# A change to a kernel

A Trainium2 kernel in raw Bass. Each change is traced through the code before it is run; then its result is given, and at the end why.

## The inputs

From the reference program:

~~~python
kernel_name = 'mk_adj_resnorm_d2_adj_r2_98bf58'
~~~

The reference program's inputs, by name, type and shape:

~~~text
x: float32 [4096, 128]
adj: float32 [4096, 4096]
L0_gnn_W: float32 [128, 128]
L0_gnn_attn_src: float32 [8, 16]
L0_gnn_attn_dst: float32 [8, 16]
L0_gnn_edge_W: float32 [8, 1]
L0_gnn_edge_b: float32 [8]
L0_gnn_fuse_W: float32 [128, 128]
L0_gnn_fuse_b: float32 [128]
L0_gnn_ln_g: float32 [128]
L0_gnn_ln_b: float32 [128]
L1_gnn_H_v: float32 [128, 1]
~~~

## The kernel

This version passes the check below. Lines that stand in the diff are not repeated here, as marked.

~~~python
from contextlib import ExitStack
import concourse.bass as bass
# ... lines 3 to 8 stand in the diff
RMAX = bass.bass_isa.ReduceOp.max
P = 128
N = 4096
F = 128
H = 8
D = F // H
HP = 32
HG = P // HP
NG = H // HG
NT = N // P
IB = 1024
NB = N // IB
HALF = 512
NH = IB // HALF
TB = IB // P
XW = 132
CH = 512
NC = N // CH
TC = CH // P
ALPHA = 0.2
# ... lines 29 to 68 stand in the diff
        d_max = sb("d_max", [P, H])
        d_top = sb("d_top", [P, H])
# ... lines 71 to 112 stand in the diff
        var_ready = sem("var_ready")
        std_ready = sem("std_ready")
# ... lines 115 to 129 stand in the diff
            sp.dma_start(w_sb[:, :], w).then_inc(consts_in, 16)
# ... lines 131 to 161 stand in the diff
                for q in range(2):
                    pool.wait_ge(hid_mm, tt * 2 + q + 1)
                    nc.gpsimd.tensor_copy(xT_tile[:, q, :], xT_all[:, bass.ds(tt * 2 * P + q * P, P)]).then_inc(xT_tile_ready, 1)
            pool.wait_ge(d_max_ready, 1)
            nc.gpsimd.partition_all_reduce(d_top[:, :], d_max[:, :], P, RMAX).then_inc(d_top_ready, 1)
            pool.wait_ge(score_max_ready, 1)
            nc.gpsimd.partition_all_reduce(score_top[:, 1:2], score_top[:, 0:1], P, RMAX).then_inc(score_top_ready, 1)
# ... lines 169 to 276 stand in the diff
            for n in range(3):
                if n == 2:
# ... lines 279 to 373 stand in the diff
                return v.unsqueeze(2).to_broadcast([P, NT, F])
            def row(n):
                return rows_sb[:, n, :].unsqueeze(1).to_broadcast([P, NT, F])
            def normalise(dst, n):
                link(nc.vector.tensor_reduce(stat[:, 0, :], tiles(y_all), AX.X, ALU.add))
                link(nc.vector.tensor_scalar(stat[:, 0, :], stat[:, 0, :], 1.0 / F, None, ALU.mult))
                link(nc.vector.tensor_tensor(tiles(y_all), tiles(y_all), wide(stat[:, 0, :]), ALU.subtract))
                link(nc.vector.tensor_tensor(sq_all, y_all, y_all, ALU.mult))
                link(nc.vector.tensor_reduce(stat[:, 1, :], tiles(sq_all), AX.X, ALU.add))
# ... lines 383 to 395 stand in the diff
            nc.vector.tensor_reduce(score_top[:, 0:1], stat[:, 4, :], AX.X, ALU.max).then_inc(score_max_ready, 1)
# ... lines 397 to 424 stand in the diff
    import concourse.bacc as bacc
    from concourse import mybir as _mybir
    from concourse.bass_utils import run_bass_kernel_spmd
    x, adj, w, fuse_w = (np.asarray(a) for a in (x, adj, L0_gnn_W, L0_gnn_fuse_W))
    adj_t = adj.T.reshape(NT, P, NB, IB).transpose(2, 0, 1, 3).reshape(NB * NT * P, IB)
    attn = np.zeros((F, 2 * H), x.dtype)
    for h in range(H):
        attn[h * D:(h + 1) * D, h] = np.asarray(L0_gnn_attn_src)[h]
        attn[h * D:(h + 1) * D, H + h] = np.asarray(L0_gnn_attn_dst)[h]
    fuse = np.zeros((HG, HP, NG, F), x.dtype)
    fuse[:, 0:D] = fuse_w.T.reshape(NG, HG, D, F).transpose(1, 2, 0, 3)
    select = np.zeros((P, P), x.dtype)
    for c in range(HG):
# ... lines 438 to 445 stand in the diff
    args.append(nc.dram_tensor("out", x.shape, _mybir.dt.from_np(x.dtype), kind="ExternalOutput").ap())
    gnn_kernel(nc, *args)
    return run_bass_kernel_spmd(nc, [arrays], core_ids=[0]).results[0]["out"]
~~~

## The check

Each version is built for the chip and then run in the instruction-level simulator with its race detector on. The run must end, and the outputs must be finite and agree with the reference within bounds. A version can fail by a data race, a semaphore race, a deadlock, NaN or inf, wrong values, a read of memory that it has not written, or a refusal by the build. The simulator fills memory that was never written with NaN and refuses most reads of bytes that still belong to an earlier tile. The race detector takes semaphore waits and drains, with what follows from them, as order. Queue order serves between TensorE's matmuls and transposes, except in the row-tile case below; on another engine it does not order a compute instruction's write after an earlier compute instruction's read, whatever the distance. It also counts as data races, when nothing orders them, two engines on one PSUM bank and 32-partition quadrant, reads included; two matmuls from different row tiles of one tiling mode into one bank and quadrant; and two Pool instructions in which different Q7 cores both read or both write the same 16 partitions, the cores being counted from each operand's start partition. A wait on an engine's compute instruction covers its earlier compute instructions. Most reads of SBUF or PSUM bytes last written under another tensor's name are refused, padding included.

## Change 1, to the kernel above

~~~diff
--- before.py
+++ after.py
@@ -3,6 +3,7 @@
 from concourse import mybir
 F32 = mybir.dt.float32
 U32 = mybir.dt.uint32
+F32R = mybir.dt.float32r
 ALU = mybir.AluOpType
 ACT = mybir.ActivationFunctionType
 AX = mybir.AxisListType
@@ -29,40 +30,56 @@
 EPS = 1e-5
 NO_EDGE = -float(2.0 ** 100)
 W_MIN = 1e-25
-def gnn_kernel(nc, xT, x, adjT, wT, w, attn, edge, fuse, rows, select, out):
+QR = HP + H
+RING = 8
+ES = 4
+CONSTS = 10
+AGG0 = 2 * NG
+SC0 = 2
+def gnn_kernel(nc, xT, x, adjT, wT, w, attn, edge, edge_col, fuse, rows, select, pick, ident, out):
+    z_rows = nc.dram_tensor("z_rows", [H, N], F32, kind="Internal").ap()
+    z_inv_rows = nc.dram_tensor("z_inv_rows", [H, N], F32, kind="Internal").ap()
     with ExitStack() as ctx:
         def sb(name, shape, dt=F32):
             return ctx.enter_context(nc.sbuf_tensor(name, shape, dt))
         def sem(name):
             return ctx.enter_context(nc.semaphore(name))
         adj_in = sb("adj_in", [P, 2, IB])
-        no_edge = sb("no_edge", [P, IB])
-        signed = sb("signed", [P, 2, 2 * IB])
-        low = sb("low", [P, 2, IB])
+        pos = sb("pos", [P, IB])
+        hi = sb("hi", [P, 2, 2 * IB], F32R)
+        lo = sb("lo", [P, 2, IB], F32R)
+        fifth = sb("fifth", [P, NT * XW])
+        fifth_v = fifth[:, 0:4 * IB].rearrange("p (q n) -> p q n", q=2)
+        x1 = fifth[:, :].rearrange("p (t c) -> p t c", c=XW)
         big = sb("big", [P, 2 * H * IB])
         weights = big[:, :].rearrange("p (s h n) -> p s h n", s=2, h=H)
         xT_all = big[:, 0:N]
+        pick_in = big[:, N:N + H * P].rearrange("p (h n) -> p h n", h=H)
+        q_all = big[0:QR, 2 * N:3 * N]
         y_all = big[:, 0:N]
         sq_all = big[:, N:2 * N]
         x_all = big[:, 2 * N:3 * N]
         e_all = big[:, 3 * N:4 * N].rearrange("p (s n) -> p s n", s=4)
-        s_rows = sb("s_rows", [P, H * IB])
-        x1 = s_rows[:, 0:NT * XW].rearrange("p (t c) -> p t c", c=XW)
+        q_rows = sb("q_rows", [P, N], F32R)
         hid = sb("hid", [P, NT * F])
         agg = sb("agg", [P, NG, N])
-        xT_blk = sb("xT_blk", [P, IB])
+        ring = agg[:, :, :].rearrange("p g (s n) -> p (g s) n", n=IB)
         xT_tile = sb("xT_tile", [P, 2, P])
         h_tile = sb("h_tile", [P, 2, H, HP])
         proj = sb("proj", [P, F + H])
         w_sb = sb("w_sb", [P, F])
         attn_sb = sb("attn_sb", [P, 2 * H])
-        src_dst = sb("src_dst", [P, 2 * H])
+        src_cols = sb("src_cols", [P, QR])
         edge_sb = sb("edge_sb", [P, 2, H])
+        col_sb = sb("col_sb", [QR, 2])
+        col_w = sb("col_w", [QR, 3])
         w_abs = sb("w_abs", [P, H])
         w_inv = sb("w_inv", [P, H])
-        s_scale = sb("s_scale", [P, H])
-        s_bias = sb("s_bias", [P, H])
-        w_sign = sb("w_sign", [1, H], U32)
+        w_sign = sb("w_sign", [P, H], U32)
+        w_sgn = sb("w_sgn", [P, H])
+        signed_id = sb("signed_id", [P, H, P], F32R)
+        pick_sb = sb("pick_sb", [P, H, P], F32R)
+        ident_sb = sb("ident_sb", [P, P])
         d_all = sb("d_all", [P, NT * H])
         up_bias = sb("up_bias", [P, NT * H])
         exp_bias = sb("exp_bias", [P, NT * H])
@@ -71,42 +88,53 @@
         fuse_sb = sb("fuse_sb", [P, NG, F])
         rows_sb = sb("rows_sb", [P, 4, F])
         sel_sb = sb("sel_sb", [P, P])
-        z_inv = no_edge[:, :].rearrange("p (g n) -> p g n", g=NG)
-        agg_n = low[:, 0, :].rearrange("p (g n) -> p g n", g=NG)
+        z_sb = sb("z_sb", [P, H * N // P])
         z1_fix = sb("z1_fix", [P, TB])
+        agg_n = adj_in
         stat = sb("stat", [P, 8, NT])
         score_top = sb("score_top", [P, 2])
         ps = ctx.enter_context(nc.psum_tensor("ps", [P, 8, HALF], F32))
         acc = ps[:, 0:NG * NH, :].rearrange("p (g b) n -> p g b n", b=NH)
+        z_ps = ps[:, NG * NH:8, :].rearrange("p (s b) n -> p s b n", b=NH)
         consts_in = sem("consts_in")
         xT_in = sem("xT_in")
-        xT_blk_in = sem("xT_blk_in")
-        xT_blk_free = sem("xT_blk_free")
         x_in = sem("x_in")
-        adj_in_sem = [sem("adj_in_even"), sem("adj_in_odd")]
+        adj_arrived = [sem(f"adj_arrived_{q}") for q in range(2)]
         adj_free = sem("adj_free")
         src_dst_mm = sem("src_dst_mm")
         proj_ready = sem("proj_ready")
         xT_tile_ready = sem("xT_tile_ready")
         hid_mm = sem("hid_mm")
+        hid_copied = sem("hid_copied")
         hid_ready = sem("hid_ready")
+        heads_ready = sem("heads_ready")
+        q_mm = sem("q_mm")
+        q_scaled = sem("q_scaled")
+        q_ready = sem("q_ready")
         vec = sem("vec")
         d_max_ready = sem("d_max_ready")
         d_top_ready = sem("d_top_ready")
         setup_ready = sem("setup_ready")
-        s_mm = sem("s_mm")
-        s_ready = sem("s_ready")
         h_tile_ready = sem("h_tile_ready")
         no_edge_ready = sem("no_edge_ready")
         pos_ready = sem("pos_ready")
-        neg_ready = sem("neg_ready")
-        low_ready = sem("low_ready")
+        hi_ready = sem("hi_ready")
+        abs_ready = sem("abs_ready")
+        lo_ready = sem("lo_ready")
+        fifth_ready = sem("fifth_ready")
+        fifth_neg_ready = sem("fifth_neg_ready")
+        z_mm = sem("z_mm")
         score_ready = sem("score_ready")
         weight_ready = sem("weight_ready")
         agg_mm = sem("agg_mm")
         agg_ready = sem("agg_ready")
         zeroed = sem("zeroed")
-        z_mm = sem("z_mm")
+        z_out = sem("z_out")
+        z_in = sem("z_in")
+        z_inv_ready = sem("z_inv_ready")
+        z_inv_out = sem("z_inv_out")
+        z_inv_in = sem("z_inv_in")
+        spread_mm = sem("spread_mm")
         agg_n_ready = sem("agg_n_ready")
         y_mm = sem("y_mm")
         y_ready = sem("y_ready")
@@ -115,15 +143,16 @@
         score_max_ready = sem("score_max_ready")
         score_top_ready = sem("score_top_ready")
         x1_ready = sem("x1_ready")
+        ring_arrived = [sem(f"ring_arrived_{q}") for q in range(RING)]
+        ring_free = sem("ring_free")
         e_raw = sem("e_raw")
         e_ready = sem("e_ready")
         l1_mm = sem("l1_mm")
+        l1_z = sem("l1_z")
         l1_out = sem("l1_out")
+        out_ready = sem("out_ready")
         stored = sem("stored")
-        vec_out = sem("vec_out")
-        half_ready = sem("half_ready")
-        z_inv_ready = sem("z_inv_ready")
-        z1_ready = sem("z1_ready")
+        STEPS = NB * NT
         block = ctx.enter_context(nc.Block())
         @block.sync
         def _(sp):
@@ -131,31 +160,44 @@
             sp.dma_start(attn_sb[:, :], attn).then_inc(consts_in, 16)
             sp.dma_start(proj[:, 0:F], wT).then_inc(consts_in, 16)
             sp.dma_start(edge_sb[:, :, :], edge.partition_broadcast(P)).then_inc(consts_in, 16)
+            sp.dma_start(col_sb[:, :], edge_col).then_inc(consts_in, 16)
             sp.dma_start(fuse_sb[:, :, :], fuse).then_inc(consts_in, 16)
             sp.dma_start(rows_sb[:, :, :], rows.partition_broadcast(P)).then_inc(consts_in, 16)
             sp.dma_start(sel_sb[:, :], select).then_inc(consts_in, 16)
+            sp.dma_start(ident_sb[:, :], ident).then_inc(consts_in, 16)
+            sp.dma_start(pick_in, pick).then_inc(consts_in, 16)
             sp.dma_start(xT_all, xT).then_inc(xT_in, 16)
-            with sp.Fori(0, NB) as ib:
-                sp.wait_ge(xT_blk_free, ib + 1)
-                sp.dma_start(xT_blk[:, :], xT[:, bass.ds(ib * IB, IB)]).then_inc(xT_blk_in, 16)
-                with sp.Fori(0, NT // 2) as jj:
-                    for q in range(2):
-                        k = ib * NT + jj * 2 + q
-                        sp.wait_ge(adj_free, k + 1)
-                        sp.dma_start(adj_in[:, q, :], adjT[bass.ds(k * P, P), :]).then_inc(adj_in_sem[q], 16)
-            sp.wait_ge(agg_mm, 2 + NB * NT)
+            with sp.Fori(0, STEPS // 2) as kk:
+                for q in range(2):
+                    sp.wait_ge(adj_free, kk * 2 + q + 1)
+                    sp.dma_start(adj_in[:, q, :], adjT[bass.ds(kk * 2 * P + q * P, P), :]).then_inc(adj_arrived[q], 16)
+            sp.wait_ge(adj_free, STEPS + 1)
+            sp.dma_start(adj_in[:, 0, :], adjT[0:P, :]).then_inc(adj_arrived[0], 16)
+            sp.wait_ge(agg_mm, AGG0 + NG * STEPS)
             sp.dma_start(x_all.rearrange("p (t f) -> p t f", f=F), x.rearrange("(t p) f -> p t f", p=P)).then_inc(x_in, 16)
-            with sp.Fori(0, NB * NT // 2) as kk:
-                for q in range(2):
-                    sp.wait_ge(adj_free, NB * NT + kk * 2 + q + 1)
-                    sp.dma_start(adj_in[:, q, :], adjT[bass.ds(kk * 2 * P + q * P, P), :]).then_inc(adj_in_sem[q], 16)
-            sp.wait_ge(vec_out, 1)
-            sp.dma_start(out.rearrange("(t p) f -> p t f", p=P), y_all.rearrange("p (t f) -> p t f", f=F)).then_inc(stored, 16)
+            sp.wait_ge(agg_ready, 1 + NB * NG * NH)
+            for g in range(NG):
+                sp.dma_start(z_rows[g * HG:(g + 1) * HG, :], agg[D:P:HP, g, :]).then_inc(z_out, 16)
+            sp.wait_ge(z_out, NG * 16)
+            sp.dma_start(z_sb[:, :], z_rows.rearrange("h (a b) -> (h a) b", b=H * N // P)).then_inc(z_in, 16)
+            sp.wait_ge(z_inv_ready, 1)
+            sp.dma_start(z_inv_rows.rearrange("h (a b) -> (h a) b", b=H * N // P), z_sb[:, :]).then_inc(z_inv_out, 16)
+            sp.wait_ge(z_inv_out, 16)
+            for g in range(NG):
+                sp.dma_start(agg[D:P:HP, g, :], z_inv_rows[g * HG:(g + 1) * HG, :]).then_inc(z_inv_in, 16)
+            sp.wait_ge(y_ready, 1 + NC)
+            with sp.Fori(0, STEPS // RING) as kk:
+                for q in range(RING):
+                    sp.wait_ge(ring_free, kk * RING + q + 1)
+                    sp.dma_start(ring[:, q, :], adjT[bass.ds(kk * (RING * P) + q * P, P), :]).then_inc(ring_arrived[q], 16)
+            sp.wait_ge(out_ready, 1)
+            sp.dma_start(out.rearrange("(t p) f -> p t f", p=P), sq_all.rearrange("p (t f) -> p t f", f=F)).then_inc(stored, 16)
             sp.wait_ge(stored, 16)
         @block.gpsimd
         def _(pool):
             nc.gpsimd.memset(h_tile[:, :, :, :], 0.0).then_inc(zeroed, 1)
-            pool.wait_ge(zeroed, 1)
+            nc.gpsimd.memset(src_cols[:, :], 0.0).then_inc(zeroed, 1)
+            pool.wait_ge(zeroed, 2)
             nc.gpsimd.memset(h_tile[:, :, :, D:D + 1], 1.0).then_inc(zeroed, 1)
             pool.wait_ge(xT_in, 16)
             with pool.Fori(0, NT // 2) as tt:
@@ -169,108 +211,140 @@
         @block.tensor
         def _(pe):
             pe.sem_inc(hid_mm, 2)
-            pe.sem_inc(xT_blk_free, 1)
-            pe.sem_inc(agg_mm, 2)
-            pe.wait_ge(consts_in, 7 * 16)
+            pe.sem_inc(agg_mm, AGG0)
+            pe.sem_inc(z_mm, H)
+            pe.sem_inc(y_mm, 1)
+            pe.sem_inc(l1_mm, ES)
+            pe.wait_ge(consts_in, CONSTS * 16)
             nc.tensor.matmul(ps[:, 0, 0:2 * H], w_sb[:, :], attn_sb[:, :], start=True, stop=True).then_inc(src_dst_mm, 1)
-            pe.wait_ge(proj_ready, 2)
+            pe.wait_ge(proj_ready, 3)
             with pe.Fori(0, NT // 2) as tt:
                 for q in range(2):
                     pe.wait_ge(xT_tile_ready, tt * 2 + q + 1)
                     pe.wait_ge(hid_ready, tt * 2 + q + 1)
                     nc.tensor.matmul(ps[:, q, 0:F + H], xT_tile[:, q, :], proj[:, :], start=True, stop=True).then_inc(hid_mm, 1)
+            for c in range(N // HALF):
+                if c >= 4:
+                    pe.wait_ge(q_scaled, c - 3)
+                nc.tensor.matmul(ps[0:QR, 4 + c % 4, :], src_cols[:, :], xT_all[:, c * HALF:(c + 1) * HALF],
+                                 start=True, stop=True).then_inc(q_mm, 1)
+            sign = [pe.snap(nc.tensor.value_load(w_sign[0:1, h:h + 1], min_val=0, max_val=1) * IB) for h in range(H)]
             pe.wait_ge(hid_ready, NT + 2)
-            pe.wait_ge(zeroed, 2)
+            pe.wait_ge(zeroed, 3)
+            pe.wait_ge(q_ready, 3)
+            pe.wait_ge(setup_ready, 1)
             with pe.Fori(0, NB) as ib:
-                pe.wait_ge(xT_blk_in, ib * 16 + 16)
-                for n in range(H * NH):
-                    h, b = divmod(n, NH)
-                    pe.wait_ge(s_ready, ib * (H * NH) + n + 1)
-                    last = nc.tensor.matmul(ps[:, 4 + n % 4, :], src_dst[:, h:h + 1].to_broadcast([P, P]),
-                                            xT_blk[:, b * HALF:(b + 1) * HALF], start=True, stop=True)
-                    last.then_inc(s_mm, 1)
-                pe.wait_ge(s_mm, (ib + 1) * (H * NH))
-                pe.sem_inc(xT_blk_free, 1)
-                pe.wait_ge(agg_ready, ib * (NG * NH))
-                def step(k, q, start, stop):
+                def sums(k, q, h):
+                    s = h % 2
+                    if h == 0:
+                        pe.wait_ge(abs_ready, k + 1)
+                        pe.wait_ge(lo_ready, k + 1)
+                    pe.wait_ge(score_ready, k * H + h + 1)
+                    for b in range(NH):
+                        nc.tensor.matmul(z_ps[:, s, b, :], signed_id[:, h, :], hi[:, q, bass.ds(sign[h] + b * HALF, HALF)], start=True, stop=False)
+                        nc.tensor.matmul(z_ps[:, s, b, :], signed_id[:, h, :], lo[:, q, b * HALF:(b + 1) * HALF], start=False, stop=False)
+                    for b in range(NH):
+                        last = nc.tensor.matmul(z_ps[:, s, b, :], pick_sb[:, h, :], q_rows[:, bass.ds(ib * IB + b * HALF, HALF)], start=False, stop=True)
+                    last.then_inc(z_mm, 1)
+                def gather(k, q, g, start, stop):
                     pe.wait_ge(h_tile_ready, k + 1)
-                    for g in range(NG):
-                        pe.wait_ge(weight_ready, k * H + (g + 1) * HG)
-                        for b in range(NH):
-                            for c in range(HG):
-                                last = nc.tensor.matmul(acc[c * HP:(c + 1) * HP, g, b, :], h_tile[:, q, g * HG + c, :],
-                                                        weights[:, q, g * HG + c, b * HALF:(b + 1) * HALF],
-                                                        start=start, stop=stop)
+                    pe.wait_ge(weight_ready, k * H + (g + 1) * HG)
+                    for b in range(NH):
+                        for c in range(HG):
+                            last = nc.tensor.matmul(acc[c * HP:(c + 1) * HP, g, b, :], h_tile[:, q, g * HG + c, :],
+                                                    weights[:, q, g * HG + c, b * HALF:(b + 1) * HALF],
+                                                    start=start, stop=stop)
                     last.then_inc(agg_mm, 1)
-                step(ib * NT, 0, True, False)
-                step(ib * NT + 1, 1, False, False)
+                def step(k, q, start=False, stop=False, second=False):
+                    for h in range(H // 2):
+                        sums(k, q, h)
+                    if not start:
+                        gather(k - 1, 1 - q, 1, second, False)
+                    for h in range(H // 2, H):
+                        sums(k, q, h)
+                    if start:
+                        pe.wait_ge(agg_ready, 1 + ib * (NG * NH))
+                    gather(k, q, 0, start, stop)
+                    if stop:
+                        gather(k, q, 1, False, True)
+                step(ib * NT, 0, start=True)
+                step(ib * NT + 1, 1, second=True)
                 with pe.Fori(1, NT // 2 - 1) as jj:
                     for q in range(2):
-                        step(ib * NT + jj * 2 + q, q, False, False)
-                step(ib * NT + NT - 2, 0, False, False)
-                step(ib * NT + NT - 1, 1, False, True)
-            pe.wait_ge(agg_ready, NB * NG * NH)
+                        step(ib * NT + jj * 2 + q, q)
+                step(ib * NT + NT - 2, 0)
+                step(ib * NT + NT - 1, 1, stop=True)
+            pe.wait_ge(z_inv_in, NG * 16)
             with pe.Fori(0, NC) as c:
-                pe.wait_ge(agg_n_ready, c)
+                pe.wait_ge(agg_n_ready, c + 1)
                 for g in range(NG):
                     last = nc.tensor.matmul(ps[:, g, :], sel_sb[:, :], agg[:, g, bass.ds(c * CH, CH)], start=True, stop=True)
-                last.then_inc(z_mm, 1)
-                pe.wait_ge(agg_n_ready, c + 1)
-                pe.wait_ge(y_ready, c)
+                last.then_inc(spread_mm, 1)
+                pe.wait_ge(agg_n_ready, c + 2)
+                pe.wait_ge(y_ready, c + 1)
                 for t in range(TC):
                     for g in range(NG):
                         last = nc.tensor.matmul(ps[:, 4, t * F:(t + 1) * F], agg_n[:, g, t * P:(t + 1) * P],
                                                 fuse_sb[:, g, :], start=(g == 0), stop=(g == NG - 1))
                 last.then_inc(y_mm, 1)
             pe.wait_ge(x1_ready, 1)
-            pe.sem_inc(l1_mm, 4)
             with pe.Fori(0, NB) as ib:
-                pe.wait_ge(l1_out, ib * TB)
+                pe.wait_ge(l1_out, 1 + ib * TB)
                 def step1(k, jt, q, start, stop):
                     pe.wait_ge(e_ready, k + 1)
                     for t in range(TB):
-                        last = nc.tensor.matmul(ps[:, t, 0:F + 1], e_all[:, q, t * P:(t + 1) * P],
-                                                s_rows[:, bass.ds(jt * XW, F + 1)], start=start, stop=stop)
+                        last = nc.tensor.matmul(ps[:, t, 0:F + 1], e_all[:, q % ES, t * P:(t + 1) * P],
+                                                fifth[:, bass.ds(jt * XW, F + 1)], start=start, stop=stop)
                     last.then_inc(l1_mm, 1)
-                for q in range(4):
+                for q in range(ES):
                     step1(ib * NT + q, q, q, q == 0, False)
-                with pe.Fori(1, NT // 4 - 1) as jj:
-                    for q in range(4):
-                        step1(ib * NT + jj * 4 + q, jj * 4 + q, q, False, False)
-                for q in range(4):
-                    step1(ib * NT + NT - 4 + q, NT - 4 + q, q, False, q == 3)
+                with pe.Fori(1, NT // ES - 1) as jj:
+                    for q in range(ES):
+                        step1(ib * NT + jj * ES + q, jj * ES + q, q, False, False)
+                for q in range(ES):
+                    step1(ib * NT + NT - ES + q, NT - ES + q, q, False, q == ES - 1)
         @block.scalar
         def _(act):
             act.sem_inc(hid_ready, 2)
-            act.sem_inc(s_ready, 4)
+            act.sem_inc(agg_ready, 1)
             with act.Fori(0, NT // 2) as tt:
                 for q in range(2):
                     act.wait_ge(hid_mm, 2 + tt * 2 + q + 1)
-                    nc.scalar.copy(hid[:, bass.ds((tt * 2 + q) * F, F)], ps[:, q, 0:F]).then_inc(half_ready, 1)
-                    nc.scalar.copy(d_all[:, bass.ds((tt * 2 + q) * H, H)], ps[:, q, F:F + H]).then_inc(half_ready, 1)
-                    act.wait_ge(half_ready, (tt * 2 + q + 1) * 2)
+                    nc.scalar.copy(hid[:, bass.ds((tt * 2 + q) * F, F)], ps[:, q, 0:F]).then_inc(hid_copied, 1)
+                    nc.scalar.copy(d_all[:, bass.ds((tt * 2 + q) * H, H)], ps[:, q, F:F + H]).then_inc(hid_copied, 1)
+                    act.wait_ge(hid_copied, (tt * 2 + q + 1) * 2)
                     act.sem_inc(hid_ready, 1)
+            act.wait_ge(heads_ready, 1)
+            for c in range(N // HALF):
+                act.wait_ge(q_mm, c + 1)
+                nc.scalar.activation(q_all[:, c * HALF:(c + 1) * HALF], ps[0:QR, 4 + c % 4, :], ACT.Identity,
+                                     scale=col_w[:, 1:2], bias=col_w[:, 2:3]).then_inc(q_scaled, 1)
+            act.wait_ge(pos_ready, 2)
             act.wait_ge(setup_ready, 1)
-            act.wait_ge(zeroed, 2)
+            nc.scalar.copy(hi[:, 0, 0:IB], pos[:, :]).then_inc(hi_ready, 1)
+            nc.scalar.activation(hi[:, 0, IB:2 * IB], pos[:, :], ACT.Abs).then_inc(abs_ready, 1)
+            nc.scalar.mul(fifth_v[:, 0, 0:IB], pos[:, :], ALPHA).then_inc(fifth_ready, 1)
+            act.wait_ge(zeroed, 3)
             with act.Fori(0, NB) as ib:
-                for n in range(H * NH):
-                    h, b = divmod(n, NH)
-                    if b == 0:
-                        act.wait_ge(low_ready, ib * (NT * H) + h + 1)
-                    act.wait_ge(s_mm, ib * (H * NH) + n + 1)
-                    nc.scalar.activation(s_rows[:, h * IB + b * HALF:h * IB + (b + 1) * HALF], ps[:, 4 + n % 4, :],
-                                         ACT.Identity, scale=s_scale[:, h:h + 1], bias=s_bias[:, h:h + 1]).then_inc(s_ready, 1)
                 with act.Fori(0, NT // 2) as jj:
                     for q in range(2):
                         k = ib * NT + jj * 2 + q
                         jt = jj * 2 + q
-                        act.wait_ge(agg_mm, k + 1)
+                        act.wait_ge(agg_mm, k * NG + NG)
                         nc.scalar.copy(h_tile[:, q, :, 0:D], hid[:, bass.ds(jt * F, F)].rearrange("p (h d) -> p h d", h=H)).then_inc(h_tile_ready, 1)
                         for h in range(H):
-                            act.wait_ge(score_ready, k * H + h + 1)
+                            act.wait_ge(score_ready, SC0 + k * H + h + 1)
                             nc.scalar.activation(weights[:, q, h, :], weights[:, q, h, :], ACT.Exp,
                                                  scale=w_abs[:, h:h + 1], bias=exp_bias[:, bass.ds(jt * H + h, 1)]).then_inc(weight_ready, 1)
-                act.wait_ge(agg_mm, 2 + ib * NT + NT)
+                            if h == 2:
+                                act.wait_ge(pos_ready, k + 3)
+                                act.wait_ge(z_mm, k * H + H)
+                                nc.scalar.copy(hi[:, 1 - q, 0:IB], pos[:, :]).then_inc(hi_ready, 1)
+                            if h == 3:
+                                nc.scalar.activation(hi[:, 1 - q, IB:2 * IB], pos[:, :], ACT.Abs).then_inc(abs_ready, 1)
+                            if h == 4:
+                                nc.scalar.mul(fifth_v[:, 1 - q, 0:IB], pos[:, :], ALPHA).then_inc(fifth_ready, 1)
+                act.wait_ge(agg_mm, AGG0 + ib * (NG * NT) + NG * NT)
                 for g in range(NG):
                     for b in range(NH):
                         nc.scalar.copy(agg[:, g, bass.ds(ib * IB + b * HALF, HALF)], acc[:, g, b, :]).then_inc(agg_ready, 1)
@@ -279,95 +353,117 @@
                     act.wait_ge(score_top_ready, 1)
                     act.wait_ge(x1_ready, 1)
                     with act.Fori(0, NB) as ib:
-                        with act.Fori(0, NT // 4) as jj:
-                            for q in range(4):
-                                jt = jj * 4 + q
+                        with act.Fori(0, NT // RING) as jj:
+                            for q in range(RING):
+                                jt = jj * RING + q
                                 k = ib * NT + jt
                                 act.wait_ge(l1_mm, k + 1)
-                                act.wait_ge(adj_in_sem[q % 2], 16 * (NB * NT // 2) + ib * (16 * NT // 2) + jj * 32 + 16 * (q // 2) + 16)
-                                nc.scalar.activation(e_all[:, q, :], adj_in[:, q % 2, :], ACT.Exp,
+                                act.wait_ge(ring_arrived[q], ib * (16 * NT // RING) + jj * 16 + 16)
+                                nc.scalar.activation(e_all[:, q % ES, :], ring[:, q, :], ACT.Exp,
                                                      scale=stat[:, 4, bass.ds(jt, 1)], bias=stat[:, 5, 0:1]).then_inc(e_raw, 1)
                 act.wait_ge(var_ready, n + 1)
                 nc.scalar.sqrt(stat[:, 3, :], stat[:, 2, :]).then_inc(std_ready, 1)
         @block.vector
         def _(dve):
             chain = [0]
+            def tick(ins):
+                chain[0] += 1
+                return ins.then_inc(vec, 1)
             def link(ins):
-                chain[0] += 1
-                ins.then_inc(vec, 1)
+                tick(ins)
                 dve.wait_ge(vec, chain[0])
-            dve.sem_inc(low_ready, H)
             dve.sem_inc(adj_free, 2)
-            dve.wait_ge(consts_in, 7 * 16)
+            dve.sem_inc(pos_ready, 1)
+            dve.sem_inc(score_ready, SC0)
+            dve.sem_inc(agg_n_ready, 1)
+            dve.sem_inc(y_ready, 1)
+            dve.sem_inc(ring_free, RING)
+            dve.sem_inc(l1_out, 1)
+            dve.wait_ge(consts_in, CONSTS * 16)
+            dve.wait_ge(zeroed, 2)
             dve.wait_ge(src_dst_mm, 1)
-            nc.vector.tensor_copy(src_dst[:, :], ps[:, 0, 0:2 * H]).then_inc(proj_ready, 1)
             nc.vector.tensor_copy(proj[:, F:F + H], ps[:, 0, H:2 * H]).then_inc(proj_ready, 1)
-            nc.vector.tensor_scalar(w_sign[0:1, :], edge_sb[0:1, 0, :].bitcast(U32), 31, None, ALU.logical_shift_right).then_inc(vec, 1)
-            chain[0] += 1
-            link(nc.vector.tensor_scalar(w_abs[:, :].bitcast(U32), edge_sb[:, 0, :].bitcast(U32), 0x7FFFFFFF, None, ALU.bitwise_and))
-            link(nc.vector.tensor_scalar(w_abs[:, :], w_abs[:, :], W_MIN, None, ALU.max))
-            link(nc.vector.reciprocal(w_inv[:, :], w_abs[:, :]))
-            link(nc.vector.tensor_scalar(s_scale[:, :], w_inv[:, :], ALPHA - 1.0, None, ALU.mult))
-            link(nc.vector.tensor_tensor(s_bias[:, :], edge_sb[:, 1, :], s_scale[:, :], ALU.mult))
-            sign = [nc.vector.value_load(w_sign[0:1, h:h + 1], min_val=0, max_val=1) for h in range(H)]
-            sign = [dve.snap(s * IB) for s in sign]
+            nc.vector.tensor_copy(src_cols[:, 0:H], ps[:, 0, 0:H]).then_inc(proj_ready, 1)
+            nc.vector.tensor_copy(src_cols[:, HP:HP + H], ps[:, 0, 0:H]).then_inc(proj_ready, 1)
+            tick(nc.vector.tensor_scalar(col_w[:, 0:1].bitcast(U32), col_sb[:, 0:1].bitcast(U32), 0x7FFFFFFF, None, ALU.bitwise_and))
+            tick(nc.vector.tensor_scalar(w_abs[:, :].bitcast(U32), edge_sb[:, 0, :].bitcast(U32), 0x7FFFFFFF, None, ALU.bitwise_and))
+            link(nc.vector.tensor_scalar(w_sign[:, :], edge_sb[:, 0, :].bitcast(U32), 31, None, ALU.logical_shift_right))
+            tick(nc.vector.tensor_scalar(col_w[:, 0:1], col_w[:, 0:1], W_MIN, None, ALU.max))
+            tick(nc.vector.tensor_scalar(w_abs[:, :], w_abs[:, :], W_MIN, None, ALU.max))
+            link(nc.vector.tensor_copy(w_sgn[:, :], w_sign[:, :]))
+            tick(nc.vector.reciprocal(col_w[:, 1:2], col_w[:, 0:1]))
+            tick(nc.vector.reciprocal(w_inv[:, :], w_abs[:, :]))
+            link(nc.vector.tensor_scalar(w_sgn[:, :], w_sgn[:, :], -2.0, 1.0, ALU.mult, ALU.add))
+            link(nc.vector.tensor_scalar(col_w[:, 1:2], col_w[:, 1:2], 1.0 - ALPHA, None, ALU.mult))
+            nc.vector.tensor_tensor(col_w[:, 2:3], col_sb[:, 1:2], col_w[:, 1:2], ALU.mult).then_inc(heads_ready, 1)
+            for h in range(H):
+                tick(nc.vector.tensor_scalar(signed_id[:, h, :], ident_sb[:, :], w_sgn[:, h:h + 1], None, ALU.mult))
+            link(nc.vector.tensor_copy(pick_sb[:, :, :], pick_in))
+            sign = [dve.snap(nc.vector.value_load(w_sign[0:1, h:h + 1], min_val=0, max_val=1) * IB) for h in range(H)]
+            dve.wait_ge(q_scaled, N // HALF)
+            nc.vector.tensor_copy(q_rows[0:QR, :], q_all).then_inc(q_ready, 1)
+            dve.wait_ge(q_ready, 1)
+            nc.vector.tensor_tensor(q_rows[HP:QR, :], q_all[HP:QR, :], q_rows[HP:QR, :].bitcast(F32), ALU.subtract).then_inc(q_ready, 2)
             dve.wait_ge(hid_ready, NT + 2)
             nc.vector.tensor_reduce(d_max[:, :], d_all[:, :].rearrange("p (t h) -> p h t", h=H), AX.X, ALU.max).then_inc(d_max_ready, 1)
             d_v = d_all[:, :].rearrange("p (t h) -> p t h", h=H)
-            nc.vector.scalar_tensor_tensor(out=up_bias[:, :].rearrange("p (t h) -> p t h", h=H), in0=d_v, scalar=1.0 - ALPHA,
-                                           in1=w_inv[:, :].unsqueeze(1).to_broadcast([P, NT, H]), op0=ALU.mult, op1=ALU.mult).then_inc(vec, 1)
-            chain[0] += 1
+            tick(nc.vector.scalar_tensor_tensor(out=up_bias[:, :].rearrange("p (t h) -> p t h", h=H), in0=d_v, scalar=1.0 - ALPHA,
+                                                in1=w_inv[:, :].unsqueeze(1).to_broadcast([P, NT, H]), op0=ALU.mult, op1=ALU.mult))
             dve.wait_ge(d_top_ready, 1)
             link(nc.vector.scalar_tensor_tensor(out=exp_bias[:, :].rearrange("p (t h) -> p t h", h=H), in0=d_v, scalar=ALPHA,
                                                 in1=d_top[:, :].unsqueeze(1).to_broadcast([P, NT, H]), op0=ALU.mult, op1=ALU.subtract))
             dve.sem_inc(setup_ready, 1)
+            def masked(k, q):
+                nc.vector.tensor_scalar(pos[:, :], adj_in[:, q, :], 0.0, NO_EDGE, ALU.is_le, ALU.mult).then_inc(no_edge_ready, 1)
+                dve.wait_ge(no_edge_ready, k + 1)
+                nc.vector.tensor_tensor(pos[:, :], adj_in[:, q, :], pos[:, :], ALU.add).then_inc(pos_ready, 1)
+                dve.wait_ge(pos_ready, k + 2)
+                dve.sem_inc(adj_free, 1)
+            def rest(k, q):
+                dve.wait_ge(hi_ready, k + 1)
+                nc.vector.tensor_tensor(lo[:, q, :], pos[:, :], hi[:, q, 0:IB].bitcast(F32), ALU.subtract).then_inc(lo_ready, 1)
+            def negative(k, q):
+                dve.wait_ge(fifth_ready, k + 1)
+                nc.vector.tensor_scalar(fifth_v[:, q, IB:2 * IB].bitcast(U32), fifth_v[:, q, 0:IB].bitcast(U32),
+                                        0x80000000, None, ALU.bitwise_or).then_inc(fifth_neg_ready, 1)
+            dve.wait_ge(adj_arrived[0], 16)
+            masked(0, 0)
+            rest(0, 0)
+            negative(0, 0)
             with dve.Fori(0, NB) as ib:
                 with dve.Fori(0, NT // 2) as jj:
                     for q in range(2):
                         jt = jj * 2 + q
                         k = ib * NT + jt
-                        dve.wait_ge(adj_in_sem[q], ib * (8 * NT) + jj * 16 + 16)
-                        dve.wait_ge(pos_ready, k)
-                        nc.vector.tensor_scalar(no_edge[:, :], adj_in[:, q, :], 0.0, NO_EDGE, ALU.is_le, ALU.mult).then_inc(no_edge_ready, 1)
-                        dve.wait_ge(no_edge_ready, k + 1)
-                        dve.wait_ge(score_ready, k * H)
-                        nc.vector.tensor_tensor(signed[:, q, 0:IB], adj_in[:, q, :], no_edge[:, :], ALU.add).then_inc(pos_ready, 1)
-                        dve.wait_ge(pos_ready, k + 1)
-                        dve.sem_inc(adj_free, 1)
-                        nc.vector.tensor_scalar(signed[:, q, IB:2 * IB].bitcast(U32), signed[:, q, 0:IB].bitcast(U32),
-                                                0x80000000, None, ALU.bitwise_or).then_inc(neg_ready, 1)
-                        dve.wait_ge(neg_ready, k + 1)
-                        def lower(h):
-                            if q == 0:
-                                dve.wait_ge(s_ready, 4 + ib * (H * NH) + (h + 1) * NH)
-                            dve.wait_ge(score_ready, k * H + h - 1) if h >= 1 else None
-                            nc.vector.scalar_tensor_tensor(out=low[:, h % 2, :], in0=signed[:, q, bass.ds(sign[h], IB)], scalar=ALPHA,
-                                                           in1=s_rows[:, h * IB:(h + 1) * IB], op0=ALU.mult, op1=ALU.add).then_inc(low_ready, 1)
-                        def upper(h):
+                        dve.wait_ge(fifth_neg_ready, k + 1)
+                        for h in range(H):
                             if h % HG == 0:
-                                dve.wait_ge(agg_mm, k + 1)
-                            dve.wait_ge(low_ready, H + k * H + h + 1)
-                            nc.vector.scalar_tensor_tensor(out=weights[:, q, h, :], in0=signed[:, q, bass.ds(sign[h], IB)],
-                                                           scalar=up_bias[:, bass.ds(jt * H + h, 1)], in1=low[:, h % 2, :],
+                                dve.wait_ge(agg_mm, k * NG + h // HG + 1)
+                            dve.wait_ge(z_mm, H + k * H + h + 1)
+                            nc.vector.scalar_tensor_tensor(out=weights[:, q, h, :], in0=z_ps[:, h % 2, :, :].rearrange("p b n -> p (b n)"),
+                                                           scalar=up_bias[:, bass.ds(jt * H + h, 1)],
+                                                           in1=fifth_v[:, q, bass.ds(sign[h], IB)],
                                                            op0=ALU.add, op1=ALU.max).then_inc(score_ready, 1)
-                        lower(0)
-                        for h in range(H):
-                            if h + 1 < H:
-                                lower(h + 1)
-                            upper(h)
-            dve.wait_ge(agg_mm, 2 + NB * NT)
+                            if h == 0:
+                                dve.wait_ge(adj_arrived[1 - q], ib * (8 * NT) + jj * 16 + 16 * (1 + q))
+                                dve.wait_ge(abs_ready, k + 1)
+                                dve.wait_ge(lo_ready, k + 1)
+                                masked(k + 1, 1 - q)
+                            if h == 5:
+                                rest(k + 1, 1 - q)
+                            if h == 7:
+                                negative(k + 1, 1 - q)
+            dve.wait_ge(z_in, 16)
+            nc.vector.reciprocal(z_sb[:, :], z_sb[:, :]).then_inc(z_inv_ready, 1)
             with dve.Fori(0, NC) as c:
-                dve.wait_ge(z_mm, c + 1)
-                dve.wait_ge(agg_n_ready, c)
-                nc.vector.reciprocal(z_inv, ps[:, 0:NG, :]).then_inc(z_inv_ready, 1)
-                dve.wait_ge(z_inv_ready, c + 1)
-                dve.wait_ge(y_mm, c)
-                nc.vector.tensor_tensor(agg_n, agg[:, :, bass.ds(c * CH, CH)], z_inv, ALU.mult).then_inc(agg_n_ready, 1)
+                dve.wait_ge(spread_mm, c + 1)
                 dve.wait_ge(y_mm, c + 1)
+                nc.vector.tensor_tensor(agg_n[:, :, 0:CH], agg[:, :, bass.ds(c * CH, CH)], ps[:, 0:NG, :], ALU.mult).then_inc(agg_n_ready, 1)
+                dve.wait_ge(y_mm, c + 2)
                 nc.vector.tensor_tensor(y_all[:, bass.ds(c * CH, CH)].rearrange("p (t f) -> p t f", f=F),
                                         ps[:, 4, :].rearrange("p (t f) -> p t f", f=F),
                                         rows_sb[:, 0, :].unsqueeze(1).to_broadcast([P, TC, F]), ALU.add).then_inc(y_ready, 1)
-            dve.wait_ge(y_ready, NC)
+            dve.wait_ge(y_ready, 1 + NC)
             def tiles(v):
                 return v.rearrange("p (t f) -> p t f", f=F)
             def wide(v):
@@ -383,13 +479,13 @@
                 nc.vector.tensor_scalar(stat[:, 2, :], stat[:, 1, :], 1.0 / F, EPS, ALU.mult, ALU.add).then_inc(var_ready, 1)
                 dve.wait_ge(std_ready, n)
                 link(nc.vector.reciprocal(stat[:, 6, :], stat[:, 3, :]))
-                link(nc.vector.tensor_tensor(dst, tiles(y_all), wide(stat[:, 6, :]), ALU.mult))
-            normalise(tiles(y_all), 1)
+                return nc.vector.tensor_tensor(dst, tiles(y_all), wide(stat[:, 6, :]), ALU.mult)
+            link(normalise(tiles(y_all), 1))
             link(nc.vector.tensor_tensor(tiles(y_all), tiles(y_all), row(1), ALU.mult))
             link(nc.vector.tensor_tensor(tiles(y_all), tiles(y_all), row(2), ALU.add))
             dve.wait_ge(x_in, 16)
             link(nc.vector.scalar_tensor_tensor(out=y_all, in0=y_all, scalar=0.0, in1=x_all, op0=ALU.max, op1=ALU.add))
-            normalise(x1[:, :, 0:F], 2)
+            link(normalise(x1[:, :, 0:F], 2))
             link(nc.vector.memset(x1[:, :, F:F + 1], 1.0))
             link(nc.vector.tensor_tensor(tiles(sq_all), x1[:, :, 0:F], row(3), ALU.mult))
             link(nc.vector.tensor_reduce(stat[:, 4, :], tiles(sq_all), AX.X, ALU.add))
@@ -397,28 +493,27 @@
             dve.wait_ge(score_top_ready, 1)
             nc.vector.tensor_scalar(stat[:, 5, 0:1], score_top[:, 1:2], 0.0, -1.0, ALU.max, ALU.mult).then_inc(x1_ready, 1)
             with dve.Fori(0, NB) as ib:
-                with dve.Fori(0, NT // 4) as jj:
-                    for q in range(4):
-                        k = ib * NT + jj * 4 + q
+                with dve.Fori(0, NT // RING) as jj:
+                    for q in range(RING):
+                        k = ib * NT + jj * RING + q
                         dve.wait_ge(e_raw, k + 1)
-                        nc.vector.scalar_tensor_tensor(out=e_all[:, q, :], in0=adj_in[:, q % 2, :], scalar=0.0, in1=e_all[:, q, :],
+                        nc.vector.scalar_tensor_tensor(out=e_all[:, q % ES, :], in0=ring[:, q, :], scalar=0.0, in1=e_all[:, q % ES, :],
                                                        op0=ALU.not_equal, op1=ALU.mult).then_inc(e_ready, 1)
                         dve.wait_ge(e_ready, k + 1)
-                        dve.sem_inc(adj_free, 1)
-                dve.wait_ge(l1_mm, 4 + ib * NT + NT)
+                        dve.sem_inc(ring_free, 1)
+                dve.wait_ge(l1_mm, ES + ib * NT + NT)
                 z1 = ps[:, :, F:F + 1].rearrange("p t o -> p (t o)")
-                nc.vector.tensor_scalar(z1_fix[:, :], z1, 0.0, None, ALU.is_equal).then_inc(z1_ready, 1)
-                dve.wait_ge(z1_ready, ib * 3 + 1)
-                nc.vector.tensor_tensor(z1_fix[:, :], z1_fix[:, :], z1, ALU.add).then_inc(z1_ready, 1)
-                dve.wait_ge(z1_ready, ib * 3 + 2)
-                nc.vector.reciprocal(z1_fix[:, :], z1_fix[:, :]).then_inc(z1_ready, 1)
-                dve.wait_ge(z1_ready, ib * 3 + 3)
+                nc.vector.tensor_scalar(z1_fix[:, :], z1, 0.0, None, ALU.is_equal).then_inc(l1_z, 1)
+                dve.wait_ge(l1_z, ib * 3 + 1)
+                nc.vector.tensor_tensor(z1_fix[:, :], z1_fix[:, :], z1, ALU.add).then_inc(l1_z, 1)
+                dve.wait_ge(l1_z, ib * 3 + 2)
+                nc.vector.reciprocal(z1_fix[:, :], z1_fix[:, :]).then_inc(l1_z, 1)
+                dve.wait_ge(l1_z, ib * 3 + 3)
                 for t in range(TB):
                     nc.vector.scalar_tensor_tensor(out=y_all[:, bass.ds(ib * IB + t * F, F)], in0=ps[:, t, 0:F], scalar=z1_fix[:, t:t + 1],
-                                                   in1=s_rows[:, bass.ds(ib * (TB * XW) + t * XW, F)], op0=ALU.mult, op1=ALU.add).then_inc(l1_out, 1)
-            dve.wait_ge(l1_out, NB * TB)
-            normalise(tiles(sq_all), 3)
-            nc.vector.tensor_copy(y_all, sq_all).then_inc(vec_out, 1)
+                                                   in1=fifth[:, bass.ds(ib * (TB * XW) + t * XW, F)], op0=ALU.mult, op1=ALU.add).then_inc(l1_out, 1)
+            dve.wait_ge(l1_out, 1 + NB * TB)
+            normalise(tiles(sq_all), 3).then_inc(out_ready, 1)
 def kernel(x, adj, L0_gnn_W, L0_gnn_attn_src, L0_gnn_attn_dst, L0_gnn_edge_W, L0_gnn_edge_b, L0_gnn_fuse_W,
            L0_gnn_fuse_b, L0_gnn_ln_g, L0_gnn_ln_b, L1_gnn_H_v):
     import numpy as np
@@ -438,8 +533,14 @@
         select[c * HP + D, c * HP:(c + 1) * HP] = 1.0
     rows = np.stack([np.asarray(a).reshape(F) for a in (L0_gnn_fuse_b, L0_gnn_ln_g, L0_gnn_ln_b, L1_gnn_H_v)])
     edge = np.stack([np.asarray(L0_gnn_edge_W).reshape(H), np.asarray(L0_gnn_edge_b).reshape(H)])
-    arrays = {"xT": x.T, "x": x, "adjT": adj_t, "wT": w.T, "w": w, "attn": attn, "edge": edge,
-              "fuse": fuse.reshape(P, NG, F), "rows": rows, "select": select}
+    edge_col = np.zeros((HP + H, 2), x.dtype)
+    edge_col[0:H] = edge_col[HP:HP + H] = edge.T
+    pick = np.zeros((P, H, P), x.dtype)
+    for h in range(H):
+        pick[h, h] = pick[HP + h, h] = 1.0
+    arrays = {"xT": x.T, "x": x, "adjT": adj_t, "wT": w.T, "w": w, "attn": attn, "edge": edge, "edge_col": edge_col,
+              "fuse": fuse.reshape(P, NG, F), "rows": rows, "select": select,
+              "pick": pick, "ident": np.eye(P, dtype=x.dtype)}
     arrays = {n: np.ascontiguousarray(a) for n, a in arrays.items()}
     nc = bacc.Bacc("TRN2", target_bir_lowering=False, num_devices=1)
     args = [nc.dram_tensor(n, a.shape, _mybir.dt.from_np(a.dtype), kind="ExternalInput").ap() for n, a in arrays.items()]
~~~

### Trace

1. Hunks, in order.
- Constants: F32R, QR=40, RING=8, ES=4, CONSTS=10, AGG0=4, SC0=2. Two internal DRAM tensors, `z_rows` and `z_inv_rows`.
- Buffers: `no_edge`, `signed`, `low`, `s_rows` and `xT_blk` go. `pos`, `hi`, `lo`, `fifth`, `q_rows`, `src_cols`, `signed_id`, `pick_sb`, `ident_sb` and `z_sb` come. `ring` is a view of `agg`; `agg_n` is `adj_in`; `z_ps` takes PSUM banks 4-7.
- Semaphores: new chains for hi, lo, fifth, z, q and ring.
- Sync: three more constant loads, one extra adjacency load, a z round trip through DRAM, a ring for layer 1.
- Pool: a memset of `src_cols`.
- PE: q matmuls, then `sums` in F32R, then `gather` delayed by half a step, then spread and layer 1.
- ACT: q scaling, hi/abs/fifth, exp.
- DVE: sign columns, `q_rows`, masked/rest/negative, one score op per head.
- Host: `edge_col`, `pick`, `ident`.

2. Space. The large tensors are adj_in 8192, pos 4096, hi 16384, lo 8192, fifth 16896, big 65536, q_rows 16384, hid 16384 and agg 32768, which make 184832. The small ones come to about 22076 (signed_id and pick_sb 4096 each, h_tile and rows_sb 2048 each, the rest lower). The total is 206908 bytes. The Trainium skill's SBUF page gives about 208 KiB usable, 212992 bytes, so roughly 6 KB remain.

3. `w_sign` on PE: `nc.tensor.value_load(w_sign[0:1, h:h + 1], ...)`. Is its DVE writer ordered before it? `proj_ready` 3 comes too early, since it precedes the shift. But for c=4 PE waits `q_scaled` ≥ 1, which ACT posts only after `act.wait_ge(heads_ready, 1)`, and DVE posts `heads_ready` after linking the `w_sign` write. That chain orders it.

4. Banks 4-7 at the start. q matmul c writes bank 4+c%4, and c=4 waits for the ACT read of c=0. The first `sums` waits `q_ready` 3. DVE reaches that after `q_scaled` 8, then +1 and +2. All ACT reads are finished by then.

5. Slot reuse in `z_ps`. Let e = k*8+h. PE waits `score_ready` e+1, and the counter starts at 2, so e-1 real scores are done and the reader of e-2 (same slot h%2) has finished. For e=0 and e=1 the preset serves. DVE waits `z_mm` 8+e+1, which is e+1 real groups. The last, e=1023, gives 1032 = 8+1024. The counts agree.

6. `weights` reuse. DVE waits `agg_mm` 2k+1 for heads 0-3, preset 4, so 2k-3 gathers are done. Issue order is g0(0), g1(0), g0(1) and so on, and g0 of k-2 is number 2k-3. For heads 4-7 the wait is 2k+2, so number 2k-2, which is g1 of k-2. Neither half is written early.

7. Could the half-step delay deadlock? At step k PE runs sums 0-3, gather(k-1,1), sums 4-7, gather(k,0). gather(k-1,1) needs the exps of step k-1, and ACT's only block inside that step is at h==2: `pos_ready` k-1+3 and `z_mm` (k-1)*8+8, real (k-1)*8. DVE's `masked(k, ...)` comes after its head 0 of step k-1. Nothing waits backwards. ACT copies `h_tile` after `agg_mm` 2k+2, which is g1 of k-2.

8. `pos`, `hi`, `lo`. `masked(k+1)` waits `abs_ready` and `lo_ready` k+1; the fifth read of `pos` closed with `fifth_ready` k+1 in `negative(k)`. ACT rewrites `hi[1-q]` once all sums of step k-1 are done, and DVE rewrites `lo[1-q]` after `hi_ready` k+2, which follows that. The extra last pass, k=127, waits `adj_arrived[0]` 3*256+15*16+32 = 1040 = 65*16, and Sync issues 64+1 loads there. Good to the final trip.

9. Signed values. With sign 1, `hi` at offset IB holds |pos| and the identity is negated, giving -adj for an edge. For a masked entry it gives -2^100 with `lo` 0. The arithmetic holds.

10. The third matmul of `sums`: `nc.tensor.matmul(z_ps[:, s, b, :], pick_sb[:, h, :], q_rows[:, bass.ds(ib * IB + b * HALF, HALF)], ...)`. Both operands span all 128 partitions. Who writes each? `pick_sb` is copied whole from `pick_in`, which the DMA of `pick` fills: 128 partitions, ones at h and 32+h, zeros elsewhere. `q_rows = sb("q_rows", [P, N], F32R)` is a tensor of its own, not a view. Its writers are `nc.vector.tensor_copy(q_rows[0:QR, :], q_all)`, which is partitions 0-39, and `tensor_tensor(q_rows[HP:QR, :], ...)`, which is 32-39.

11. Is there a write for partitions 40-127? Pool's memsets name `h_tile`, `src_cols` and `h_tile` again. The DVE memset is on `x1`. No DMA names `q_rows`. The q matmul output is `ps[0:QR, ...]` and ACT writes `q_all`, itself `big[0:QR, ...]`. The zeroed `src_cols` only fills columns 8-31 of the stationary operand, hence partitions 8-31 of q. So partitions 40-127 of `q_rows` are never written.

12. Do the zeros of `pick` protect the sum? The array contracts over all 128 partitions, and zero times the simulator's NaN fill is NaN. The first `sums(0, 0, 0)` therefore reads unwritten memory and spoils all of `z_ps[:, 0]`. This is met on every schedule, at the first step of the main loop.

13. Remaining places, briefly. `agg[D:P:HP, g, :]` steps partitions in dim 0 of a DMA only. The two `z_out` stores are waited at their full 32. The ring starts after `y_ready` 1+NC, past all `agg` reads. In the score op, `z_ps` is the only PSUM tensor input, as the PSUM page demands for VectorE; the scalar and `in1` lie in SBUF.

14. Weighing. The synchronisation and the counts examined close. The certain fault is the full-height read of `q_rows` with only 40 partitions filled, in the first group of score matmuls. Its nature is a read of memory never written; NaN in the scores is how it would show if the read itself were not stopped. The forecast is failure on the unwritten read, with NaN as the second reading.

Verdict before the run: it reads memory that it has not written, or goes out of bounds (chance of passing: 4 in 100).

### Result

The version read memory that it had not written, or went out of bounds.

~~~text
RuntimeError: Attempt to read data for sbuf tensor q_rows (id: 12) accessed memory that's partially uninitialized
~~~

## Trying a fix

Steps 10 to 12 found this: the message names `q_rows`, whose partitions 40 to 127 stay unwritten under the third matmul of `sums`. This repair puts finite values there; copying `pick_in` supplies zeros and keeps the full-height matmul in its row tile.

~~~diff
--- before.py
+++ after.py
@@ -399,4 +399,6 @@
             for h in range(H):
                 tick(nc.vector.tensor_scalar(signed_id[:, h, :], ident_sb[:, :], w_sgn[:, h:h + 1], None, ALU.mult))
+            for b in range(NB):
+                tick(nc.vector.tensor_copy(q_rows[:, b * IB:(b + 1) * IB], big[:, N:N + H * P]))
             link(nc.vector.tensor_copy(pick_sb[:, :, :], pick_in))
             sign = [dve.snap(nc.vector.value_load(w_sign[0:1, h:h + 1], min_val=0, max_val=1) * IB) for h in range(H)]
~~~

Four copies of 1024 columns fill all 4096 columns on every partition. Partitions 40 to 127 keep zeros; the later q writes replace 0 to 39. The following `link` waits for all five copies, and `q_ready` 3 carries that order to PE. No space or preset changes. The copy into F32R matches the one for `pick_sb`. The remaining risk is a second fault in the main loop or later, which the early stop hid. Chance of passing: 77 in 100.

The patched version passed the check.

The run confirms that filling every partition of `q_rows` is enough for the check; the patched version was not run on a chip. It cures the fault: real zeros now stand in partitions 40 to 127. No wait is added, because the existing `link` also covers the four copies, and no part of the change is given up. Limiting both operands of the third matmul to `0:QR` is another place to mend, which no run tested.

## Why change 1 failed

The deciding rule is the check's refusal of a read of memory that was not written; it falls on the bytes read, whatever they are multiplied by. Before the change the score matmul streamed `xT_blk`, which a DMA from `xT` filled on all 128 partitions. On a chip the leftover bytes would be multiplied by zero, which drops out if they are finite; harm there is unsettled.

The trace in hindsight. Steps 10 to 12 decided it. The NaN in `z_ps` of step 12 is not what the run reported, since the read itself was refused.

Step 7 is false in "ACT's only block inside that step is at h==2". ACT also waits `agg_mm` at `k * NG + NG` before the `h_tile` copy, and `score_ready` at `SC0 + k * H + h + 1` before every exp. These are further edges that its deadlock argument has to carry.

The space sum, 184832 + 22076 = 206908, recounts. So does the last adjacency wait, 768 + 240 + 32 = 1040. The patched version settles the deadlock and ordering doubts for the simulator, as the repair adds only four copies ahead of an existing `link`, with no new semaphore or preset.

To carry over. When a change hands an instruction an operand that covers more than its writers fill, such as a moving operand over all 128 partitions that relies on zeros in the stationary operand, check that every byte the operand reads is written and that the write is ordered before the read, or narrow the operand to what is written.
